# A change to a kernel

A Trainium2 kernel in raw Bass. Each change is traced through the code before it is run; then its result is given, and at the end why.

## The inputs

From the reference program:

~~~python
kernel_name = 'mk_perceiver_d2_seqx_r2_ca94e5'
~~~

The reference program's inputs, by name, type and shape:

~~~text
x: float32 [16, 64, 512]
ctx_1024: float32 [16, 512, 512]
mask_S2_ik0: int32 [512]
L0_xattn_qkv_w: float32 [1536, 512]
L0_xattn_proj_w: float32 [512, 512]
L0_xattn_proj_b: float32 [512]
L0_attn_Wq: float32 [512, 512]
L0_attn_bq: float32 [512]
L0_attn_Wk: float32 [512, 512]
L0_attn_bk: float32 [512]
L0_attn_Wv: float32 [512, 512]
L0_attn_bv: float32 [512]
L0_attn_Wp: float32 [32, 32]
L0_ffn_k0: bool [1024, 2048]
L0_ffn_k1: bool [2048, 2048]
L0_ffn_k2: bool [2048, 512]
L0_ffn_s0: float32 []
L0_ffn_s1: float32 []
L0_ffn_s2: float32 []
L1_xattn_Wq: float32 [512, 512]
L1_xattn_bq: float32 [512]
L1_xattn_Wk: float32 [512, 512]
L1_xattn_bk: float32 [512]
L1_xattn_Wv: float32 [512, 512]
L1_xattn_bv: float32 [512]
L1_attn_Wq: float32 [512, 1024]
L1_attn_bq: float32 [1024]
L1_attn_Wk: float32 [512, 1024]
L1_attn_bk: float32 [1024]
L1_attn_Wv: float32 [512, 1024]
L1_attn_bv: float32 [1024]
L1_attn_Wo: float32 [1024, 512]
L1_attn_bo: float32 [512]
L1_ffn_clip_x: float32 [1]
L1_ffn_clip_down: float32 [1]
L1_ffn_w_gate: float32 [1408, 512]
L1_ffn_w_up: float32 [1408, 512]
L1_ffn_w_down: float32 [512, 1408]
~~~

## The kernel

This version passes the check below. Parts that the changes do not touch are left out, as marked.

~~~python
from contextlib import ExitStack
import numpy as np
import concourse.bass as bass
from concourse import mybir
F32 = mybir.dt.float32
F32R = mybir.dt.float32r
F16 = mybir.dt.float16
BF16 = mybir.dt.bfloat16
U8 = mybir.dt.uint8
I32 = mybir.dt.int32
ALU = mybir.AluOpType
ACT = mybir.ActivationFunctionType
AX_X = mybir.AxisListType.X
P = 128
D = 512
KC = D // P
BATCH, SEQ = 16, 64
TOKENS = BATCH * SEQ
TILES = TOKENS // P
# ... lines 20 to 22 left out
QMAX = 127.0
ROUND = 1.5 * 2.0 ** 23
SIGN_SHIFTS = (2.0 ** -4, 2.0 ** -5)
class Core:
# ... lines 27 to 29 left out
    def sbuf(self, stack, name, shape, dtype=F32):
        return stack.enter_context(self.nc.sbuf_tensor(name, shape, dtype))
    def psum(self, stack, name, shape, dtype=F32):
        return stack.enter_context(self.nc.psum_tensor(name, shape, dtype))
    def sem(self, stack, name):
        s = self.nc.alloc_semaphore(name)
        self.sems.append(s)
        return s
# ... lines 38 to 57 left out
        sem = lambda n: core.sem(stack, f"{tag}_{n}")
        self.core, self.io, self.scale = core, io, scale
# ... lines 60 to 133 left out
def cross_attention(core, block, tag, front, qw_sb, kw_sb, m_hi, m_lo, ctx_rows, ctx_cols, qw, kw, vw, out_bias, scale, mask=None, proj=None,
                    biases=None, clip=None, x=None, identity=None, following=None, spare_weights=None, context=None, outputs=None, freed=None, successor=None):
    nc = core.nc
    xres, ident = core.xres, core.ident
# ... lines 138 to 140 left out
    with ExitStack() as st:
        sb = lambda n, s, d=F32: core.sbuf(st, f"{tag}_{n}", s, d)
        sem = lambda n: core.sem(st, f"{tag}_{n}")
# ... lines 144 to 189 left out
        bank = core.bank
        S_BANK = ET_BANK = AT_BANK = [0, 1]
# ... lines 192 to 433 left out
        def _(act):
# ... lines 435 to 439 left out
            def copy_queries(n, half):
# ... lines 441 to 443 left out
                else:
                    for a in range(2):
                        c = 2 * half + a
                        ins = act.activation(qT[:, c, :], bank[Q_BANK[half]][:, a * PT:(a + 1) * PT], ACT.Identity,
                                             bias=u_col[:, c:c + 1], scale=scale)
# ... lines 449 to 517 left out
        def _(dve):
# ... lines 519 to 530 left out
            def split_x(n):
                for s in range(2):
                    dve.wait_ge(xhi_ok, 2 * n + s + 1)
                    at = slice(s * P, (s + 1) * P)
# ... lines 535 to 648 left out
        def _(pool):
# ... lines 650 to 654 left out
            if biases is not None:
                pool.wait_ge(small_in, 16 * n_small)
                pool.memset(ones[:, :], 1.0).then_inc(prep, 1)
                for n, (mix, weights, by) in enumerate(((q_mix, qw_sb, bk_sb), (k_mix, kw_sb, bq_sb))):
                    for k in range(KC):
# ... lines 660 to 662 left out
                        part = term if k else mix
# ... lines 664 to 697 left out
class Rounding:
    def __init__(self, core, stack, io):
        nc = core.nc
        I = io["f1_wg"].shape[0]
        IC = I // P
        self.I, self.IC = I, IC
        counts = (IC, IC, KC)
        firsts = (0, IC, 2 * IC)
        maxima, steps, inverses = (core.sbuf(stack, f"f1_w_{n}", [P, sum(counts)]) for n in ("max", "step", "inv"))
# ... lines 707 to 719 left out
        for rows, cols, kept in ((io["f1_wg"], io["f1_wgT"], self.gate), (io["f1_wu"], io["f1_wuT"], self.up)):
# ... lines 721 to 734 left out
def head_attention(core, block, tag, heads, front, weights, x_done, sign_weights, sign_inputs, sign_scales):
    nc = core.nc
    xres, ident = core.xres, core.ident
    HD = D // heads
    PT = 2 * P
    PAIRS = heads // 2
    TURNS = TILES // 2
    FIRST = TURNS
    with ExitStack() as st:
        sb = lambda n, s, d=F32: core.sbuf(st, f"{tag}_{n}", s, d)
        sem = lambda n: core.sem(st, f"{tag}_{n}")
# ... lines 746 to 763 left out
        bank = core.bank
        K_BANK = [4, 5]
        Q_BANK = [0, 1]
        S_BANK = [[0, 1], [2, 3]]
# ... lines 768 to 812 left out
        def _(pe):
# ... lines 814 to 840 left out
            def scores(s, n):
                for g in (2 * n, 2 * n + 1):
                    cols = slice((g % 2) * 4 * SEQ, (g % 2 + 1) * 4 * SEQ)
# ... lines 844 to 902 left out
        def _(act):
# ... lines 904 to 908 left out
            def exponentials(i, s, n):
                act.wait_ge(max_ok, 4 * i + 2 * s + n + 1)
                for j in range(8):
                    h = 8 * n + j
                    ins = act.activation(e_sb[s][n][:, j * SEQ:(j + 1) * SEQ], bank[S_BANK[s][n]][:, j * SEQ:(j + 1) * SEQ], ACT.Exp,
                                         bias=nmax[s][:, h:h + 1], accum_out=total[s][:, h:h + 1])
# ... lines 915 to 917 left out
            def turn(i, first, last):
# ... lines 919 to 925 left out
                for g in range(2):
                    act.wait_ge(q_done, 2 * i + g + 1)
                    for a in range(2):
                        c = 2 * g + a
                        ins = act.activation(qT[:, c, :], bank[Q_BANK[g]][:, a * PT:(a + 1) * PT], ACT.Identity,
                                             bias=bq_col[:, c:c + 1])
# ... lines 932 to 955 left out
        def _(dve):
# ... lines 957 to 968 left out
            def split_x(n):
                for s in range(2):
                    dve.wait_ge(xhi_ok, 2 * (FIRST + n) + s + 1)
                    at = slice(s * P, (s + 1) * P)
# ... lines 973 to 993 left out
            def sign_scale_steps():
# ... lines 995 to 999 left out
                dve.tensor_scalar(sgn[:, 1:2], sgn[:, 1:2], -1.0, SIGN_SHIFTS[1], ALU.add, ALU.mult).then_inc(sc, 1)
                dve.tensor_tensor(s_abs[:, 0:2], s_abs[:, 0:2], scales_in[:, 0:2], ALU.max).then_inc(sc, 1)
                dve.wait_ge(sc, 5)
                dve.tensor_tensor(s_abs[:, 3:4], s_abs[:, 0:1], s_abs[:, 1:2], ALU.mult).then_inc(sc, 1)
                dve.wait_ge(sc, 6)
                dve.tensor_scalar(out_scale[:, :], s_abs[:, 3:4], scales_in[:, 2:3], 4.0 * 2.0 / (SIGN_SHIFTS[0] * SIGN_SHIFTS[1]),
                                  ALU.mult, ALU.mult).then_inc(sc, 1)
                dve.wait_ge(sc, 7)
            def turn(i, first, last):
# ... lines 1009 to 1020 left out
                dve.tensor_tensor(expanded[:, i, :], upper[:, i, :], lower[:, i, :], ALU.subtract).then_inc(sign_ok, 1)
# ... lines 1022 to 1026 left out
                if not first:
                    for s in range(2):
                        at = bass.ts(2 * i + s - 2, P)
                        dve.wait_ge(fhi_ok, 2 * i + s - 1)
                        dve.tensor_tensor(fT_lo[:, :, at], as_chunks(bank[F_BANK[s]][:, :]), fT_hi[:, :, at],
                                          ALU.subtract).then_inc(flo_ok, 1)
# ... lines 1033 to 1049 left out
                for s in range(2):
                    dve.memset(core.spare[:, 4 + s:5 + s], 0.0)
                    kept = core.stats[:, 2 * i + s, :] if last else fstats[:, s, :]
                    dve.bn_stats(kept, xres[:, 2 * i + s, :]).then_inc(next_stats, 1)
# ... lines 1054 to 1068 left out
        def _(pool):
            def rstd(n):
                pool.wait_ge(var_ok, 2 * (FIRST + n) + 2)
                pool.tensor_tensor(mv[:, :, 2], mv[:, :, 1], core.eps[:, 0:1].to_broadcast([P, 2]), ALU.add).then_inc(rstd_ok, 1)
                pool.wait_ge(rstd_ok, 2 * (FIRST + n) + 1)
                pool.tensor_tensor(mv[:, :, 3], mv[:, :, 2], core.minus_half[:, 0:1].to_broadcast([P, 2]), ALU.pow).then_inc(rstd_ok, 1)
            def normalise_signs(n, again):
                pool.wait_ge(fvar_ok, 2 * n + 2)
                pool.tensor_tensor(fmv[:, :, 2], fmv[:, :, 1], core.eps[:, 0:1].to_broadcast([P, 2]), ALU.add).then_inc(frstd_ok, 1)
                pool.wait_ge(frstd_ok, 2 * n + 1)
                pool.tensor_tensor(fmv[:, :, 3], fmv[:, :, 2], core.minus_half[:, 0:1].to_broadcast([P, 2]), ALU.pow).then_inc(frstd_ok, 1)
                pool.wait_ge(frstd_ok, 2 * n + 2)
                for s in range(2):
                    if again:
                        pool.wait_ge(fT_done, 2 * n + s - 1)
                    pool.tensor_scalar(fn[s][:, :], xres[:, 2 * n + s, :], fmv[:, s, 0:1], fmv[:, s, 3:4],
                                       ALU.subtract, ALU.mult).then_inc(fn_ok, 1)
# ... lines 1086 to 1088 left out
            def turn(i, first, last, again=True):
                if not first:
                    normalise_signs(i - 1, again)
                for s in range(2):
                    pool.wait_ge(xn_ok, 2 * (FIRST + i) + s + 1)
                    pool.tensor_tensor(xres[:, 2 * i + s, :], xres[:, 2 * i + s, :], out_bias[:, :], ALU.add).then_inc(xb_ok, 1)
# ... lines 1095 to 1101 left out
class RotaryFront:
    def __init__(self, core, tag, heads, io, scale):
        F = io["s1_wv"].shape[1]
# ... lines 1105 to 1108 left out
        self.heads, self.F, self.FC, self.NB, self.scale, self.tag = heads, F, FC, NB, scale, tag
# ... lines 1110 to 1148 left out
        sem = lambda n: core.sem(None, f"{tag}_{n}")
# ... lines 1150 to 1166 left out
        cols = lambda t, n: t[:, :, n * D:(n + 1) * D]
# ... lines 1168 to 1188 left out
    def split_lo(self, dve, n):
        _, raw, hi, lo = self.pieces[n]
        dve.wait_ge(self.hi_ok, n + 1)
        dve.tensor_tensor(lo, raw, hi.bitcast(F32), ALU.subtract).then_inc(self.lo_ok, 1)
    def scale_bias(self, dve):
        dve.wait_ge(self.small_in, 16 * self.N_SMALL)
        dve.tensor_scalar(self.bq_col[:, :], self.bq_col[:, :], self.scale, None, ALU.mult).then_inc(self.scaled_ok, 1)
# ... lines 1196 to 1205 left out
    def add_bias(self, pool, xres, row):
        pool.tensor_tensor(xres[:, row, :], xres[:, row, :], self.out_bias[:, :], ALU.add).then_inc(self.xb_ok, 1)
class FfnFront:
    def __init__(self, core, tag, weights, clips):
        self.core, self.weights, self.clips, self.tag = core, weights, clips, tag
        I, IC = weights.I, weights.IC
        HT = TOKENS // 2
        with ExitStack() as early:
            sb = lambda n, s, d=F32: core.sbuf(early, f"{tag}_{n}", s, d)
            self.gT = sb("gT", [P, KC, I], BF16)
            self.uT = sb("uT", [P, KC, I], BF16)
            self.dT = sb("dT", [P, IC, D], BF16)
            self.xT_q = sb("xT_q", [P, KC, TOKENS], BF16)
            self.d_row = sb("d_row", [P, D])
# ... lines 1220 to 1222 left out
            self.plus_round = sb("plus_round", [P, 1])
# ... lines 1224 to 1227 left out
            self.a_max = sb("a_max", [P, 2])
            self.a_all = sb("a_all", [P, 2])
            self.a_step = sb("a_step", [P, 2])
            self.a_inv = sb("a_inv", [P, 2])
            self.h_max = sb("h_max", [P, 2 * IC])
            sb("unused", [P, 1128])
            self.inner = sb("inner", [P, IC, TOKENS])
            self.y32 = [sb(f"y{n}", [P, D]) for n in range(2)]
            self.xT = sb("xT", [P, KC, TOKENS])
            sb("under_stats", [P, 24])
            self.xn = [sb(f"xn{n}", [P, D]) for n in range(6)]
            self.inner_q = sb("inner_q", [P, IC, TOKENS], BF16)
            self.silu = [sb(f"silu{n}", [P, HT]) for n in range(2)]
        self.bank = [core.bank[n] for n in (2, 3, 2, 3, 6, 7, 2, 3)]
    def open_semaphores(self):
        sem = lambda n: self.core.sem(None, f"{self.tag}_{n}")
# ... lines 1244 to 1254 left out
    def load(self, sp):
        sp.dma_start(self.clip_in[:, :], self.clips.partition_broadcast(P)).then_inc(self.clips_in, 16)
        sp.dma_start(self.gT[:, :, :], self.weights.gate).then_inc(self.gate_in, 16)
        sp.dma_start(self.uT[:, :, :], self.weights.up).then_inc(self.up_in, 16)
        sp.dma_start(self.d_row[:, :], self.weights.step_row.partition_broadcast(P)).then_inc(self.row_in, 16)
        sp.dma_start(self.dT[:, :, :], self.weights.down).then_inc(self.down_in, 16)
    def transpose(self, pe, t):
        pe.wait_ge(self.xn_ok, t + 1)
        if t in (2, 3):
            pe.wait_ge(self.xT_ok, t - 1)
        if t in (6, 7):
            pe.wait_ge(self.xT_ok, t - 3)
        for k in range(KC):
            mm = pe.transpose(self.bank[t][:, k * P:(k + 1) * P], self.xn[t % 6][:, k * P:(k + 1) * P], self.core.ident[:, :])
        mm.then_inc(self.xT_done, 1)
    def copy(self, act, t):
        act.wait_ge(self.xT_done, t + 1)
        act.copy(self.xT[:, :, t * P:(t + 1) * P], self.bank[t][:, :].rearrange("p (k n) -> p k n", k=KC)).then_inc(self.xT_ok, 1)
# ... lines 1273 to 1275 left out
    def variances(self, dve, first, last):
# ... lines 1277 to 1280 left out
        dve.tensor_scalar(self.var[:, first:last], self.mv[:, first:last, 1], LN_EPS, None, ALU.add).then_inc(self.var_ok, 1)
# ... lines 1282 to 1285 left out
    def normalise(self, dve, n, t):
# ... lines 1287 to 1289 left out
        dve.tensor_scalar(self.xn[t % 6][:, :], self.core.xres[:, t, :], self.mv[:, t, 0:1], self.rstd[:, t:t + 1],
                          ALU.subtract, ALU.mult).then_inc(self.xn_ok, 1)
        dve.wait_ge(self.xn_ok, t + 1)
        dve.tensor_reduce(self.a_rows[:, t:t + 1], self.xn[t % 6][:, :], AX_X, ALU.max, apply_absolute_value=True).then_inc(self.rowmax_ok, 1)
def rotary_attention(core, block, rot, front, x_done, scale, ffn, finished):
    xres, ident = core.xres, core.ident
    heads, F, NB, FC = rot.heads, rot.F, rot.NB, rot.FC
    HD = F // heads
# ... lines 1298 to 1301 left out
    HB = D // HD
    TURNS = TILES // 2
    AHEAD = TURNS
    with ExitStack() as st:
        sem = lambda n: core.sem(st, f"{rot.tag}_{n}")
# ... lines 1307 to 1315 left out
        bank = core.bank
        S_BANK = [[0, 1], [2, 3]]
# ... lines 1318 to 1355 left out
        ffn.open_semaphores()
# ... lines 1357 to 1361 left out
        def _(pe):
# ... lines 1363 to 1383 left out
            def project_values(s, banks):
                for n in banks:
                    cols = slice(n * D, (n + 1) * D)
# ... lines 1387 to 1391 left out
            def scores(i, s, groups):
                for g in groups:
                    at = bank[S_BANK[s][g // 2]]
                    cols = slice((g % 2) * 4 * SEQ, (g % 2 + 1) * 4 * SEQ)
# ... lines 1396 to 1412 left out
            def attend(i, s):
                pe.wait_ge(att_ok, NB * (2 * i + s + 1))
                pe.wait_ge(v_ok, 2 * i + s + 1)
                for n in range(2):
                    pe.wait_ge(pT_ok, 4 * i + 2 * s + n + 1)
                    for j in range(4):
                        m = 4 * n + j
                        cols = slice(2 * m % HB * HD, (2 * m % HB + 2) * HD)
# ... lines 1421 to 1486 left out
        def _(act):
# ... lines 1488 to 1491 left out
            def turn(i, first, last=False):
                for m, (done, read, col, by) in enumerate(((k_done, k_read, bk_col, 1.0), (q_done, q_read, bq_col, scale))):
                    for g in range(GROUPS):
# ... lines 1495 to 1497 left out
                        for a in range(2):
                            c = g + GROUPS * a
                            ins = act.activation(pair[:, a, :], bank[PROJ_BANK[g]][:, a * PT:(a + 1) * PT], ACT.Identity,
                                                 bias=col[:, c:c + 1], scale=by)
# ... lines 1502 to 1514 left out
                for s in range(2):
                    for n in range(2):
                        act.wait_ge(max_ok, 4 * i + 2 * s + n + 1)
                        for j in range(8):
                            h = 8 * n + j
                            ins = act.activation(e_sb[n][:, j * SEQ:(j + 1) * SEQ], bank[S_BANK[s][n]][:, j * SEQ:(j + 1) * SEQ], ACT.Exp,
                                                 bias=nmax[s][:, h:h + 1], accum_out=total[s][:, h:h + 1])
# ... lines 1522 to 1541 left out
        def _(dve):
            def layernorm(first, n):
                for s in range(2):
                    dve.bn_stats(stats[:, s, :], xres[:, first + s, :]).then_inc(stats_ok, 1)
# ... lines 1546 to 1550 left out
                for s in range(2):
                    dve.tensor_scalar(xn[s][:, :], xres[:, first + s, :], mv[:, s, 0:1], mv[:, s, 3:4],
                                      ALU.subtract, ALU.mult).then_inc(xn_ok, 1)
            def split_x(n):
                for s in range(2):
                    dve.wait_ge(xhi_ok, 2 * n + s + 1)
                    at = slice(s * P, (s + 1) * P)
                    dve.tensor_tensor(xT_lo[:, :, at], as_chunks(bank[X_BANK[s]][:, :]),
                                      xT_hi[:, :, at].bitcast(F32), ALU.subtract).then_inc(xlo_ok, 1)
# ... lines 1560 to 1573 left out
            def negative_maxima(i, s, n):
                dve.wait_ge(s_done, 8 * i + 4 * s + 2 * n + 2)
                dve.tensor_reduce(nmax[s][:, 8 * n:8 * n + 8], bank[S_BANK[s][n]][:, :].rearrange("p (j k) -> p j k", j=8),
                                  AX_X, ALU.max, negate=True).then_inc(max_ok, 1)
            def normalise(i, s):
# ... lines 1579 to 1582 left out
                for n in range(NB):
                    dve.tensor_tensor(att[:, n * D:(n + 1) * D].rearrange("p (h e) -> p h e", e=HD),
                                      bank[AV_BANK[n]][:, :].rearrange("p (h e) -> p h e", e=HD),
                                      total[s][:, HB * n:HB * (n + 1)].rearrange("p (h o) -> p h o", o=1).to_broadcast([P, HB, HD]),
                                      ALU.mult).then_inc(att_ok, 1)
            def split_outputs(i, s):
                for n in range(NB):
                    dve.wait_ge(aT_ok, NB * (2 * i + s) + n + 1)
                    ins = dve.tensor_tensor(aT_lo[:, 4 * n:4 * n + 4, :], as_chunks(bank[AT_BANK[s][n]][:, :]),
                                            aT_hi[:, 4 * n:4 * n + 4, :].bitcast(F32), ALU.subtract)
                ins.then_inc(alo_ok, 1)
            def add_to_x(i, s):
                dve.wait_ge(y_done, 2 * i + s + 1)
                dve.wait_ge(xb_ok, 2 * i + s + 1)
                dve.tensor_tensor(xres[:, 2 * i + s, :], bank[s][:, :], xres[:, 2 * i + s, :], ALU.add).then_inc(x_ok, 1)
            def row_statistics(i, s):
                dve.wait_ge(x_ok, 2 * i + s + 2)
                dve.memset(core.spare[:, 4 + s:5 + s], 0.0)
                dve.bn_stats(core.stats[:, 2 * i + s, :], xres[:, 2 * i + s, :]).then_inc(next_stats, 1)
            def turn(i, first, last=False):
                next_first = (2 * i + 2) % TILES
                table = lambda n: tables[:, n:n + 1, :].to_broadcast([P, 8, SEQ])
                flat = lambda ap: ap.rearrange("p a (t n) -> p (a t) n", n=SEQ)
                def spread_keys(s, g):
                    if 4 * s + g >= 2:
                        dve.wait_ge(s_done, 8 * i + 4 * s + g - 1)
                    for a in range(AB):
                        ins = dve.tensor_tensor(
                            k_diag[g % 2][:, a, :, :].rearrange("p b (j n) -> p b j n", j=4),
                            kT[:, g, a, s * P:(s + 1) * P].rearrange("p (b o n) -> p b o n", o=1, n=SEQ).to_broadcast([P, 2, 4, SEQ]),
                            spread[:, :].rearrange("p (b j o) -> p b j o", b=1, o=1).to_broadcast([P, 2, 4, SEQ]), ALU.mult)
                    ins.then_inc(kd_ok, 1)
                for n in range(2 * GROUPS):
# ... lines 1616 to 1620 left out
                    for t in range(2):
                        ins = dve.tensor_tensor(flat(prods[t]), flat(pair[:, :, :]), table(t), ALU.mult)
# ... lines 1623 to 1636 left out
                if last:
                    dve.memset(ffn.plus_round[:, :], ROUND).then_inc(ffn.set_ok, 1)
                    dve.wait_ge(next_stats, 2 * i)
                    ffn.variances(dve, 0, 2 * i)
# ... lines 1641 to 1643 left out
                if last:
                    ffn.normalise(dve, 0, 0)
                    ffn.normalise(dve, 0, 1)
# ... lines 1647 to 1653 left out
                if last:
                    for t in range(2, 2 * i):
                        ffn.normalise(dve, 0, t)
                add_to_x(i, 0)
                if last:
                    row_statistics(i, 0)
                    dve.wait_ge(next_stats, 2 * i + 1)
                    ffn.variances(dve, 2 * i, 2 * i + 1)
                split_outputs(i, 1)
                if last:
                    ffn.normalise(dve, 1, 2 * i)
# ... lines 1665 to 1672 left out
            ffn.variances(dve, TILES - 1, TILES)
            ffn.normalise(dve, 2, TILES - 1)
        @block.gpsimd
        def _(pool):
            def rstd(n):
                pool.wait_ge(var_ok, 2 * n + 2)
                pool.tensor_tensor(mv[:, :, 2], mv[:, :, 1], core.eps[:, 0:1].to_broadcast([P, 2]), ALU.add).then_inc(rstd_ok, 1)
                pool.wait_ge(rstd_ok, 2 * n + 1)
                pool.tensor_tensor(mv[:, :, 3], mv[:, :, 2], core.minus_half[:, 0:1].to_broadcast([P, 2]), ALU.pow).then_inc(rstd_ok, 1)
            def turn(i, first, last=False):
                for s in range(2):
                    if not first:
                        pool.wait_ge(xn_ok, 2 * (i + AHEAD) + s + 1)
                        rot.add_bias(pool, xres, 2 * i + s)
                for n in range(2 * GROUPS):
                    dst = (kT if n < GROUPS else qT)[:, n % GROUPS, :, :]
                    pool.wait_ge(prod_ok, 8 * i + n + 1)
                    pool.tensor_tensor(dst[:, 0, :], prods[0][:, 0, :], prods[1][:, 1, :], ALU.subtract)
                    pool.tensor_tensor(dst[:, 1, :], prods[1][:, 0, :], prods[0][:, 1, :], ALU.add).then_inc(rope_ok, 1)
                if first:
                    rot.split_lo(pool, 3 * NB)
                if last:
                    ffn.roots(pool, 0, 0, TILES - 2)
                    ffn.roots(pool, 1, TILES - 2, TILES - 1)
                    ffn.roots(pool, 2, TILES - 1, TILES)
# ... lines 1698 to 1703 left out
def sign_mlp(core, block, tag, w0_sb, bits, xT_hi, xT_lo, w1, w2, sgn, out_scale, bits_read, finished, rounding):
    nc = core.nc
    xres, ident = core.xres, core.ident
    H = w1.shape[0] * P
    HC = H // P
    HALVES = 2
    HT = TOKENS // HALVES
    RAW = KC
    PART_TURNS = tuple((2 * n, 2 * n + 1) for n in range(13)) + ((26,), (), ())
    with ExitStack() as st:
        sb = lambda n, s, d=F32: core.sbuf(st, f"{tag}_{n}", s, d)
        sem = lambda n: core.sem(st, f"{tag}_{n}")
# ... lines 1716 to 1718 left out
        a_hi = sb("a_hi", [P, HC, HT], F16)
        a_lo = sb("a_lo", [P, HC, HT], F16)
# ... lines 1721 to 1726 left out
        b_hi = sb("b_hi", [P, HC, HT], F16)
        b_lo = sb("b_lo", [P, HC, HT], F16)
        act32 = [sb(f"act{n}", [P, HT]) for n in range(2)]
# ... lines 1730 to 1732 left out
        x_bank, h_bank, y_bank = core.bank[0:2], core.bank[2:4], core.bank[4:6]
# ... lines 1734 to 1766 left out
        def _(sp):
# ... lines 1768 to 1797 left out
            for n, (m, a) in enumerate(parts):
                part = matrices[m]["parts"][a]
                if a == 0:
                    if n:
                        sp.wait_ge(scaled_ok, n)
                    sp.dma_start(inv_row[:, 0:part["span"]], rounding.inverse_row[m].partition_broadcast(P)).then_inc(inv_in, 16)
                if n >= 2:
                    sp.wait_ge(rounded_ok, 2 * (n - 1))
                sp.dma_start(raw_part[n % 2][:, 0:part["width"]], part["src"]).then_inc(part_in[n % 2], 16)
# ... lines 1807 to 1816 left out
        def _(pe):
# ... lines 1818 to 1823 left out
            def hidden(first, k_chunks, weights, hi, lo, cols):
                with pe.Fori(0, HC // 2) as i:
                    for s in range(2):
# ... lines 1827 to 1829 left out
                        for n, part in enumerate((hi, lo)):
                            for k in range(k_chunks):
                                if k_chunks == HC:
                                    await_part(n, k, first)
                                mm = pe.matmul(h_bank[s][:, :], weights(2 * i + s, k), part[:, k, cols],
                                               start=(n == 0 and k == 0), stop=(n == 1 and k == k_chunks - 1))
                        mm.then_inc(h_done, 1)
            def transpose_last():
                for s in range(2):
                    pe.wait_ge(xn_ok, s + 1)
                    for k in range(KC):
                        mm = pe.transpose(x_bank[s][:, k * P:(k + 1) * P], xn[s][:, k * P:(k + 1) * P], ident[:, :])
                    mm.then_inc(xT_done, 1)
            for half in range(HALVES):
# ... lines 1844 to 1846 left out
                hidden(2 * half * HC, KC, lambda f, k: w0_sb[:, k, bass.ts(f, P)], xT_hi, xT_lo, slice(half * HT, (half + 1) * HT))
                if half == 0:
                    transpose_last()
                hidden((2 * half + 1) * HC, HC, lambda f, k: w1_sb[:, f, k, :], a_hi, a_lo, slice(0, HT))
                if half == 0:
                    pe.wait_ge(w2_ok, W2_RAW)
                for t in range(HT // P):
                    pe.wait_ge(y_read, half * (HT // P) + t + 1)
                    for n, part in enumerate((b_hi, b_lo)):
                        for k in range(HC):
                            if t == 0:
                                await_part(n, k, (2 * half + 2) * HC)
                            mm = pe.matmul(y_bank[t % 2][:, :], part[:, k, t * P:(t + 1) * P], w2_sb[:, k, :],
# ... lines 1860 to 1862 left out
        def _(act):
            act.preload_act_table(ACT.Relu)
            for layer in range(2 * HALVES):
                if layer == 1:
                    for s in range(2):
                        act.wait_ge(xT_done, s + 1)
                        act.copy(xT_hi[:, :, (TILES - 2 + s) * P:(TILES - 1 + s) * P],
                                 x_bank[s][:, :].rearrange("p (k n) -> p k n", k=KC)).then_inc(xhi_ok, 1)
                with act.Fori(0, HC // 2) as i:
                    for s in range(2):
                        act.wait_ge(h_done, layer * HC + 2 * i + s + 1)
                        act.wait_ge(hlo_ok, layer * HC + 2 * i + s + 1)
                        act.activation(act32[s][:, :], h_bank[s][:, :], ACT.Relu, scale=sgn[:, layer % 2:layer % 2 + 1]).then_inc(h_read, 1)
        @block.vector
        def _(dve):
# ... lines 1878 to 1880 left out
            for s in range(2):
                dve.tensor_scalar(xn[s][:, :], xres[:, TILES - 2 + s, :], mv[:, s, 0:1], rstd[:, s:s + 1],
                                  ALU.subtract, ALU.mult).then_inc(xn_ok, 1)
            def split_last():
                for s in range(2):
                    dve.wait_ge(xhi_ok, s + 1)
                    at = slice((TILES - 2 + s) * P, (TILES - 1 + s) * P)
                    dve.tensor_tensor(xT_lo[:, :, at], x_bank[s][:, :].rearrange("p (k n) -> p k n", k=KC), xT_hi[:, :, at],
                                      ALU.subtract).then_inc(xlo_ok, 1)
            def row_maxima(which):
                for n in which:
                    m, c = rows[n]
                    dve.wait_ge(row_in[n % RAW], 16 * (n // RAW + 1))
                    dve.tensor_reduce(w_max[m][:, c:c + 1], row_slots[n % RAW][:, :], AX_X, ALU.max, apply_absolute_value=True).then_inc(wmax_ok, 1)
            def long_maximum(c):
                dve.wait_ge(long_in, 16 * (c + 1))
                dve.tensor_reduce(w_max[2][:, c:c + 1], long_slot[:, :], AX_X, ALU.max, apply_absolute_value=True).then_inc(lmax_ok, 1)
            def weight_steps():
                dve.wait_ge(wmax_ok, len(rows))
                dve.wait_ge(lmax_ok, LONG)
                dve.tensor_scalar(rounding.all_step, rounding.all_max, 1.0 / QMAX, None, ALU.mult).then_inc(wstep_ok, 1)
# ... lines 1902 to 1904 left out
            def round_part(n):
# ... lines 1906 to 1910 left out
                dve.tensor_tensor(raw_cols, raw_cols, inv_row[:, matrices[m]["parts"][a]["at"]], ALU.mult).then_inc(scaled_ok, 1)
                dve.wait_ge(scaled_ok, n + 1)
                dve.tensor_scalar(raw_cols, raw_cols, ROUND, None, ALU.add).then_inc(rounded_ok, 1)
# ... lines 1914 to 1916 left out
                dve.tensor_scalar(out_cols, raw_cols, ROUND, None, ALU.subtract).then_inc(rounded_ok, 1)
            def split_hidden(first, n, s, hi, lo):
# ... lines 1919 to 1921 left out
                dve.tensor_tensor(lo[:, n, :], act32[s][:, :], hi[:, n, :], ALU.subtract).then_inc(hlo_ok, 1)
            for half in range(HALVES):
                for layer in range(2):
# ... lines 1925 to 1928 left out
                    if layer == 1:
                        for n in range(HC):
                            split_hidden(first, n, n % 2, hi, lo)
                            if half == 1:
                                for part in PART_TURNS[n]:
                                    round_part(part)
# ... lines 1935 to 1944 left out
                for t in range(HT // P):
                    dve.wait_ge(y_done, half * (HT // P) + t + 1)
                    tile = half * (HT // P) + t
                    dve.scalar_tensor_tensor(xres[:, tile, :], y_bank[t % 2][:, :], out_scale[:, 0:1], xres[:, tile, :],
                                             ALU.mult, ALU.add).then_inc(y_read, 1)
            dve.wait_ge(y_read, TILES + 2)
        @block.gpsimd
        def _(pool):
            pool.memset(core.spare[:, 1:2], 0.0).then_inc(h_read, 2)
            pool.memset(core.spare[:, 2:3], 0.0).then_inc(y_read, 2)
            pool.memset(core.spare[:, 3:4], 0.0).then_inc(hlo_ok, 2)
            pool.wait_ge(var_ok, 2)
            pool.tensor_tensor(var[:, :], mv[:, :, 1], core.eps[:, 0:1].to_broadcast([P, 2]), ALU.add).then_inc(rstd_ok, 1)
            pool.wait_ge(rstd_ok, 1)
            pool.tensor_tensor(rstd[:, :], var[:, :], core.minus_half[:, 0:1].to_broadcast([P, 2]), ALU.pow).then_inc(rstd_ok, 1)
            for f in range(HC):
                if f < 4:
                    pool.wait_ge(h_done, 4 * f + 3)
                else:
                    pool.wait_ge(h_done, HC + f - 3)
                pool.wait_ge(raw_in[f % RAW], 16 * (f // RAW + 1))
                pool.tensor_scalar(w1_sb[:, f, :, :], raw[f % RAW].rearrange("p (k f) -> p k f", k=HC), 2.0, -1.0,
                                   ALU.mult, ALU.add).then_inc(w1_ok, 1)
            nc.clear_and_free_semaphores(finished)
            for n in range(W2_RAW):
                pool.wait_ge(raw_in[n], 16 * (HC // RAW + 1))
                k = H // D
                pool.tensor_scalar(w2_sb[:, k * n:k * n + k, :], raw[n].rearrange("p (k f) -> p k f", k=k), 2.0, -1.0,
                                   ALU.mult, ALU.add).then_inc(w2_ok, 1)
        return {"weights": (h_done, 3 * HC), "context": (h_done, 4 * HC), "rest": (y_read, TILES + 2)}
def quantized_ffn(core, block, ffn, out):
# ... lines 1976 to 1992 stand in the diff
        xq_ok = sem("xq_ok")
        steps_ok = sem("steps_ok")
        g_done = sem("g_done")
        silu_ok = sem("silu_ok")
        h_ok = sem("h_ok")
        hmax_ok = sem("hmax_ok")
        hr_a = sem("hr_a")
        hr_b = sem("hr_b")
# ... lines 2001 to 2015 stand in the diff
                for s in range(HALVES):
                    if i:
                        pe.wait_ge(h_ok, 2 * (i - 1) + s + 1)
                    for w, bank in ((gT, g_bank), (uT, u_bank)):
                        for k in range(KC):
# ... lines 2021 to 2026 stand in the diff
                for s in range(HALVES):
                    for k in range(KC):
                        pe.wait_ge(xq_ok, KC * s + k + 1)
# ... lines 2030 to 2047 stand in the diff
            act.wait_ge(astep_ok, 2)
            act.wait_ge(xT_ok, TILES)
            for s in range(HALVES):
                for k in range(KC):
                    at = slice(s * HT, (s + 1) * HT)
                    act.activation(xT[:, k, at], xT[:, k, at], ACT.Identity, bias=plus_round[:, 0:1], scale=a_inv[:, 0:1]).then_inc(xr_a, 1)
            act.wait_ge(steps_ok, 2)
            for i in range(IC):
                for s in range(HALVES):
# ... lines 2057 to 2071 stand in the diff
                dve.reciprocal(a_inv[:, n:n + 1], a_step[:, n:n + 1]).then_inc(astep_ok, 1)
                dve.wait_ge(astep_ok, 2 * n + 2)
            activation_step(0)
            for n in range(HALVES * KC):
                k, at = n % KC, slice(n // KC * HT, (n // KC + 1) * HT)
                dve.wait_ge(xr_a, n + 1)
                dve.tensor_scalar(xT_q[:, k, at], xT[:, k, at], ROUND - QMAX - 1.0, ROUND, ALU.max, ALU.subtract).then_inc(xr_b, 1)
                dve.wait_ge(xr_b, n + 1)
                dve.tensor_scalar(xT_q[:, k, at], xT_q[:, k, at], QMAX, None, ALU.min).then_inc(xq_ok, 1)
                if n == KC - 1:
# ... lines 2082 to 2127 stand in the diff
        core.xres = core.sbuf(stack, "xres", [P, TILES, D])
        core.ident = core.sbuf(stack, "ident", [P, P])
        core.minus_half = core.sbuf(stack, "minus_half", [P, 1])
        core.eps = core.sbuf(stack, "eps", [P, 1])
        core.stats = core.sbuf(stack, "stats", [P, TILES, 6])
        core.spare = core.sbuf(stack, "spare", [P, 8])
        core.bank = [core.psum(stack, f"bank{n}", [P, D]) for n in range(8)]
        core.identity_b = io["identity_b"]
        core.spread = io["spread"]
        rows = lambda w: w.rearrange("(c p) n -> p c n", p=P)
        rounding = Rounding(core, stack, io)
        sign_stack = ExitStack()
        phases = ExitStack()
        with ExitStack() as queries_weights:
            shared = lambda n, s, d=F32: core.sbuf(queries_weights, n, s, d)
            wqT = shared("s0_wqT", [P, KC, D])
            with ExitStack() as early:
                cT0 = core.sbuf(early, "x0_cT0", [P, 2, KC, CTX])
                wk_raw, wv_raw, qw, kw = (core.sbuf(early, n, [P, KC, D]) for n in ("s0_wk_raw", "s0_wv_raw", "x0_qw", "x0_kw"))
            wk_hi, wq_hi, wk_lo, wv_lo = (shared(f"s0_{n}", [P, KC, D], F32R) for n in ("wk_hi", "wq_hi", "wk_lo", "wv_lo"))
            spare_weights = [shared(f"x0_{n}", [P, KC, D], F32R) for n in ("v_hi", "p_hi")]
            m_hi, m_lo = (shared(f"x0_{n}", [P, KC, D], F32R) for n in ("m_hi", "m_lo"))
            front = Front(core, queries_weights, "x0")
            weights = HeadWeights(core, queries_weights, "s0", m_hi, m_lo, wqT, wk_raw, wv_raw, wk_hi, wq_hi, wk_lo, wv_lo, io, 32 ** -0.5)
            context_stack = ExitStack()
            context = [[cT0, core.sbuf(context_stack, "x0_cT1", [P, 2, KC, CTX])],
                       [core.sbuf(context_stack, f"x0_cN{s}", [P, 2, MC, D]) for s in range(2)]]
# ... lines 2155 to 2163 left out
            sign_inputs = tuple(sign_stack.enter_context(nc.sbuf_tensor(f"f0_{n}", [P, KC, TOKENS], F16, side="right"))
# ... lines 2165 to 2170 left out
        finished, core.sems = core.sems, []
        freed = sign_mlp(core, block, "f0", w0, upper, *sign_inputs, io["f0_w1"], io["f0_w2"], sgn, out_scale, bits_read, finished, rounding)
        sign_stack.close()
        mlp_finished, core.sems = core.sems, []
        ffn = FfnFront(core, "f1", rounding, io["f1_clips"])
        rotary = RotaryFront(core, "s1", 16, io, 64 ** -0.5)
        with ExitStack() as st:
# ... lines 2178 to 2191 left out
            rotary_attention(core, block, rotary, front, (x_done, TILES + 2), rotary.scale, ffn, mlp_finished)
        quantized_ffn(core, block, ffn, io["out"])
        phases.close()
def layout(inp):
# ... lines 2196 to 2205 left out
    io = {
        "x": c(np.asarray(inp["x"]).reshape(TOKENS, D)),
# ... lines 2208 to 2245 left out
def kernel(**inputs):
# ... lines 2247 to 2250 left out
    io = {n: nc.dram_tensor(f"in_{n}_dram", a.shape, mybir.dt.from_np(a.dtype), kind="ExternalInput").ap() for n, a in arrays.items()}
    io["out"] = nc.dram_tensor(OUT, (TOKENS, D), F32, kind="ExternalOutput").ap()
# ... lines 2253 to 2255 left out
~~~

## The check

Each version is built for the chip and then run in the instruction-level simulator with its race detector on. The run must end, and the outputs must be finite and agree with the reference within bounds. A version can fail by a data race, a semaphore race, a deadlock, NaN or inf, wrong values, a read of memory that it has not written, or a refusal by the build. The simulator fills memory that was never written with NaN and refuses most reads of bytes that still belong to an earlier tile.

## Change 1, to the kernel above

~~~diff
--- before.py
+++ after.py
@@ -1976,17 +1976,25 @@
     xres, weights = core.xres, ffn.weights
     IC = weights.IC
     HALVES, HT = 2, TOKENS // 2
+    FIRST = (0, 3, 7, IC)
+    PIECES = [(0, slice(a, b)) for a, b in zip(FIRST, FIRST[1:])] + [(t, slice(0, IC)) for t in range(1, TILES)]
+    ADDED = TILES - 2
+    HD = D // 2
     with ExitStack() as st:
         sem = lambda n: core.sem(st, f"{ffn.tag}_{n}")
-        xT, inner, inner_q, y32, gT, uT, dT, d_row, xT_q, silu = (ffn.xT, ffn.inner, ffn.inner_q, ffn.y32, ffn.gT, ffn.uT, ffn.dT, ffn.d_row,
+        xT, inner, inner_q, gT, uT, dT, d_row, xT_q, silu = (ffn.xT, ffn.inner, ffn.inner_q, ffn.gT, ffn.uT, ffn.dT, ffn.d_row,
                                                                   ffn.xT_q, ffn.silu)
         plus_round, clip_s, steps, a_rows, a_max, a_all, a_step, a_inv, h_max = (ffn.plus_round, ffn.clip_s, ffn.steps, ffn.a_rows, ffn.a_max,
                                                                                  ffn.a_all, ffn.a_step, ffn.a_inv, ffn.h_max)
+        flat = xT[:, :, :].rearrange("p k n -> p (k n)")
+        y32 = [flat[:, t * D:(t + 1) * D] for t in range(TILES)]
+        half_bank = [core.bank[3], core.bank[0]]
         x_bank, g_bank, u_bank = core.bank[2:4], core.bank[4:6], core.bank[6:8]
         gate_in, up_in, down_in, row_in = ffn.gate_in, ffn.up_in, ffn.down_in, ffn.row_in
         xT_ok, clip_ok, set_ok, rowmax_ok = ffn.xT_ok, ffn.clip_ok, ffn.set_ok, ffn.rowmax_ok
         amax_ok = sem("amax_ok")
         all_ok = sem("all_ok")
+        spread_done = sem("spread_done")
         astep_ok = sem("astep_ok")
         xr_a = sem("xr_a")
         xr_b = sem("xr_b")
@@ -2001,15 +2009,26 @@
         hq_ok = sem("hq_ok")
         y_done = sem("y_done")
         y_ok = sem("y_ok")
+        half_done = sem("half_done")
+        half_ok = sem("half_ok")
+        last_stored = sem("last_stored")
         sum_ok = sem("sum_ok")
+        rows_stored = [sem(f"rows_stored{t}") for t in range(ADDED)]
         stored = sem("stored")
         @block.sync
         def _(sp):
             out_v = out.rearrange("(t p) d -> t p d", p=P)
-            for t in range(TILES):
-                sp.wait_ge(sum_ok, t + 1)
-                sp.dma_start(out_v[t, :, :], xres[:, t, :]).then_inc(stored, 16)
-            sp.wait_ge(stored, 16 * TILES)
+            sp.wait_ge(xr_a, 1)
+            for t in range(ADDED):
+                sp.dma_start(out_v[t, :, :], xres[:, t, :]).then_inc(rows_stored[t], 16)
+            sp.wait_ge(sum_ok, 1)
+            sp.dma_start(out_v[ADDED, :, :], xres[:, ADDED, :]).then_inc(last_stored, 16)
+            for n in range(2):
+                cols = slice(n * HD, (n + 1) * HD)
+                sp.wait_ge(sum_ok, n + 2)
+                sp.dma_start(out_v[ADDED + 1, :, cols], xres[:, ADDED + 1, cols]).then_inc(last_stored, 16)
+            sp.wait_ge(last_stored, 16 * 3)
+            sp.wait_ge(stored, 16 * ADDED)
         @block.tensor
         def _(pe):
             def gate_and_up(i):
@@ -2021,6 +2040,9 @@
                             mm = pe.matmul(bank[s][:, :], w[:, k, i * P:(i + 1) * P],
                                            xT_q[:, k, s * HT:(s + 1) * HT], start=(k == 0), stop=(k == KC - 1))
                     mm.then_inc(g_done, 1)
+            def spread_maxima(n):
+                pe.wait_ge(amax_ok, n + 1)
+                pe.transpose(core.bank[0][:, n * P:(n + 1) * P], a_max[:, n:n + 1].to_broadcast([P, P]), core.ident[:, :]).then_inc(spread_done, 1)
             def first_gate_and_up():
                 pe.wait_ge(gate_in, 16)
                 pe.wait_ge(up_in, 16)
@@ -2030,18 +2052,30 @@
                         for w, bank in ((gT, g_bank), (uT, u_bank)):
                             mm = pe.matmul(bank[s][:, :], w[:, k, 0:P], xT_q[:, k, s * HT:(s + 1) * HT], start=(k == 0), stop=(k == KC - 1))
                     mm.then_inc(g_done, 1)
+            spread_maxima(0)
             first_gate_and_up()
             for i in range(1, IC):
                 gate_and_up(i)
+            spread_maxima(1)
             pe.wait_ge(down_in, 16)
-            for t in range(TILES):
-                pe.wait_ge(hq_ok, t + 1)
+            for t in range(TILES - 1):
+                if t:
+                    pe.wait_ge(hq_ok, len(FIRST) - 1 + t)
                 if t >= 2:
                     pe.wait_ge(y_ok, t - 1)
                 for k in range(IC):
+                    if t == 0 and k in FIRST:
+                        pe.wait_ge(hq_ok, FIRST.index(k) + 1)
                     mm = pe.matmul(x_bank[t % 2][:, :], inner_q[:, k, t * P:(t + 1) * P], dT[:, k, :],
                                    start=(k == 0), stop=(k == IC - 1))
                 mm.then_inc(y_done, 1)
+            pe.wait_ge(hq_ok, len(PIECES))
+            pe.wait_ge(y_ok, TILES - 2)
+            for n in range(2):
+                for k in range(IC):
+                    mm = pe.matmul(half_bank[n][:, 0:HD], inner_q[:, k, TOKENS - P:TOKENS], dT[:, k, n * HD:(n + 1) * HD],
+                                   start=(k == 0), stop=(k == IC - 1))
+                mm.then_inc(half_done, 1)
         @block.scalar
         def _(act):
             act.wait_ge(set_ok, 1)
@@ -2057,15 +2091,17 @@
                     act.wait_ge(g_done, 2 * i + s + 1)
                     act.activation(silu[s][:, :], g_bank[s][:, :], ACT.Silu, scale=steps[0][:, i:i + 1]).then_inc(silu_ok, 1)
             act.wait_ge(astep_ok, 4)
-            for t in range(TILES):
-                at = slice(t * P, (t + 1) * P)
-                act.activation(inner[:, :, at], inner[:, :, at], ACT.Identity, bias=plus_round[:, 0:1], scale=a_inv[:, 1:2]).then_inc(hr_a, 1)
+            for t, chunks in PIECES:
+                part = inner[:, chunks, t * P:(t + 1) * P]
+                act.activation(part, part, ACT.Identity, bias=plus_round[:, 0:1], scale=a_inv[:, 1:2]).then_inc(hr_a, 1)
         @block.vector
         def _(dve):
             dve.wait_ge(rowmax_ok, TILES)
             dve.tensor_reduce(a_max[:, 0:1], a_rows[:, :], AX_X, ALU.max).then_inc(amax_ok, 1)
             def activation_step(n):
                 dve.wait_ge(clip_ok, 1)
+                dve.wait_ge(spread_done, n + 1)
+                dve.tensor_reduce(a_all[:, n:n + 1], core.bank[0][:, n * P:(n + 1) * P], AX_X, ALU.max).then_inc(all_ok, 1)
                 dve.wait_ge(all_ok, n + 1)
                 dve.scalar_tensor_tensor(a_step[:, n:n + 1], clip_s[:, n:n + 1], 1.0 / QMAX, a_all[:, n:n + 1], ALU.mult, ALU.mult).then_inc(astep_ok, 1)
                 dve.wait_ge(astep_ok, 2 * n + 1)
@@ -2082,46 +2118,57 @@
                     for m in range(2):
                         dve.tensor_scalar(steps[m][:, :], weights.w_step[m], a_step[:, 0:1], None, ALU.mult).then_inc(steps_ok, 1)
             dve.wait_ge(steps_ok, 2)
-            for i in range(IC):
-                for s in range(HALVES):
-                    dve.wait_ge(silu_ok, 2 * i + s + 1)
-                    dve.scalar_tensor_tensor(inner[:, i, s * HT:(s + 1) * HT], u_bank[s][:, :], steps[1][:, i:i + 1], silu[s][:, :],
-                                             ALU.mult, ALU.mult).then_inc(h_ok, 1)
-                for s in range(HALVES):
-                    dve.wait_ge(h_ok, 2 * i + s + 1)
-                    dve.tensor_reduce(h_max[:, 2 * i + s:2 * i + s + 1], inner[:, i, s * HT:(s + 1) * HT], AX_X, ALU.max,
-                                      apply_absolute_value=True).then_inc(hmax_ok, 1)
+            def multiply(i, s):
+                dve.wait_ge(silu_ok, 2 * i + s + 1)
+                dve.scalar_tensor_tensor(inner[:, i, s * HT:(s + 1) * HT], u_bank[s][:, :], steps[1][:, i:i + 1], silu[s][:, :],
+                                         ALU.mult, ALU.mult).then_inc(h_ok, 1)
+            def maximum(i, s):
+                dve.wait_ge(h_ok, 2 * i + s + 1)
+                dve.tensor_reduce(h_max[:, 2 * i + s:2 * i + s + 1], inner[:, i, s * HT:(s + 1) * HT], AX_X, ALU.max,
+                                  apply_absolute_value=True).then_inc(hmax_ok, 1)
+            for i in range(IC - 1):
+                multiply(i, 0)
+                multiply(i, 1)
+                maximum(i, 0)
+                maximum(i, 1)
+            for s in range(HALVES):
+                multiply(IC - 1, s)
+                maximum(IC - 1, s)
             dve.wait_ge(hmax_ok, HALVES * IC)
             dve.tensor_reduce(a_max[:, 1:2], h_max[:, :], AX_X, ALU.max).then_inc(amax_ok, 1)
             activation_step(1)
             def scale_outputs(t):
                 dve.wait_ge(y_done, t + 1)
-                if t >= 2:
-                    dve.wait_ge(sum_ok, t - 1)
-                dve.scalar_tensor_tensor(y32[t % 2][:, :], x_bank[t % 2][:, :], a_step[:, 1:2], d_row[:, :], ALU.mult, ALU.mult).then_inc(y_ok, 1)
+                dve.scalar_tensor_tensor(y32[t], x_bank[t % 2][:, :], a_step[:, 1:2], d_row[:, :], ALU.mult, ALU.mult).then_inc(y_ok, 1)
+            def scale_half(n):
+                cols = slice(n * HD, (n + 1) * HD)
+                dve.wait_ge(half_done, n + 1)
+                dve.scalar_tensor_tensor(y32[TILES - 1][:, cols], half_bank[n][:, 0:HD], a_step[:, 1:2], d_row[:, cols],
+                                         ALU.mult, ALU.mult).then_inc(half_ok, 1)
+                dve.wait_ge(half_ok, n + 1)
+                dve.tensor_tensor(xres[:, TILES - 1, cols], xres[:, TILES - 1, cols], y32[TILES - 1][:, cols], ALU.add).then_inc(sum_ok, 1)
             dve.wait_ge(row_in, 16)
-            for t in range(TILES):
+            for n, (t, chunks) in enumerate(PIECES):
                 at = slice(t * P, (t + 1) * P)
-                dve.wait_ge(hr_a, t + 1)
-                dve.tensor_scalar(inner_q[:, :, at], inner[:, :, at], ROUND - QMAX - 1.0, ROUND, ALU.max, ALU.subtract).then_inc(hr_b, 1)
-                dve.wait_ge(hr_b, t + 1)
-                dve.tensor_scalar(inner_q[:, :, at], inner_q[:, :, at], QMAX, None, ALU.min).then_inc(hq_ok, 1)
+                part, rounded = inner[:, chunks, at], inner_q[:, chunks, at]
+                dve.wait_ge(hr_a, n + 1)
+                dve.tensor_scalar(rounded, part, ROUND - QMAX - 1.0, ROUND, ALU.max, ALU.subtract).then_inc(hr_b, 1)
+                dve.wait_ge(hr_b, n + 1)
+                dve.tensor_scalar(rounded, rounded, QMAX, None, ALU.min).then_inc(hq_ok, 1)
                 if t >= 2:
                     scale_outputs(t - 2)
-            for t in range(TILES - 2, TILES):
-                scale_outputs(t)
+            scale_outputs(ADDED)
+            dve.wait_ge(y_ok, ADDED + 1)
+            dve.tensor_tensor(xres[:, ADDED, :], xres[:, ADDED, :], y32[ADDED], ALU.add).then_inc(sum_ok, 1)
+            for n in range(2):
+                scale_half(n)
         @block.gpsimd
         def _(pool):
-            def all_partitions(n):
-                pool.wait_ge(amax_ok, n + 1)
-                pool.partition_all_reduce(a_all[:, n:n + 1], a_max[:, n:n + 1], P, bass.bass_isa.ReduceOp.max).then_inc(all_ok, 1)
-            all_partitions(0)
-            all_partitions(1)
-            def add_outputs(t):
+            out_v = out.rearrange("(t p) d -> t p d", p=P)
+            for t in range(ADDED):
+                pool.wait_ge(rows_stored[t], 16)
                 pool.wait_ge(y_ok, t + 1)
-                pool.tensor_tensor(xres[:, t, :], xres[:, t, :], y32[t % 2][:, :], ALU.add).then_inc(sum_ok, 1)
-            for t in range(TILES):
-                add_outputs(t)
+                pool.dma_start(out_v[t, :, :], y32[t], accum_op=ALU.add).then_inc(stored, 16)
 def program(nc, io):
     with ExitStack() as stack:
         core = Core(nc)
~~~

### Trace

1. The diff, hunk by hunk.
- Hunk 1: adds `FIRST`, `PIECES`, `ADDED` = 6, `HD` = 256. `y32` becomes eight [128, 512] views of `xT` flattened. `half_bank` = banks 3 and 0. Adds semaphore `spread_done`.
- Hunk 2: adds `half_done`, `half_ok`, `last_stored`, six `rows_stored`. SP stores `xres` tiles 0–5 after `xr_a` ≥ 1, tile 6 after `sum_ok` 1, tile 7 in halves after `sum_ok` 2 and 3.
- Hunk 3: `spread_maxima(n)` transposes a broadcast `a_max` column into bank 0, columns n·128 onward.
- Hunk 4: PE calls it twice, waits on `hq_ok` per piece, runs tiles 0–6, then two half-width groups for tile 7.
- Hunk 5: ACT rounds `inner` per piece. DVE reduces bank 0 into `a_all`.
- Hunk 6: the multiply/maximum order changes, and DVE adds tiles 6 and 7. Pool's reduce and adds go, replaced by six accumulating DMAs into `out`.

2. Pieces. The line that fills `io["f1_wg"]`, from which IC's value comes, is left out. With IC > 7 there are 3 + 7 = 10 pieces: n = 0, 1, 2 cover tile 0, and piece n = 2 + t covers tile t. For t = 0, PE waits `hq_ok` 1, 2, 3 at k = 0, 3, 7. For t = 1, `len(FIRST) - 1 + t` = 4 and tile 1 is piece 3, whose count is 4. For t = 6 the wait is 9 (piece 8). The halves wait 10, which DVE reaches. The counts agree.

3. `y32` over `xT`. `flat` has KC·TOKENS = 4096 columns = 8·512. Can `y32[t]` overwrite `xT` while it is still read? The last readers are DVE's `tensor_scalar(xT_q, xT, ...)`, each followed by `dve.wait_ge(xr_b, n + 1)`, and ACT's in-place rounding, waited through `xr_a`. All of these precede `scale_outputs`. Each tile has its own view, so dropping `wait_ge(sum_ok, t - 1)` leaves no reuse. Each view is written by `scale_outputs` or `scale_half` before it is read.

4. Early store of `xres` 0–5. Is `xres` final when `xr_a` ≥ 1? ACT first waits `xT_ok` ≥ 8. `copy(t)` waits `xT_done`, `transpose(t)` waits `xn_ok`, and `normalise` reads `xres[:, t, :]` after variances that follow `next_stats`, which follow `add_to_x`. The chain orders the residual writes before the stores. Nothing writes tiles 0–5 afterwards, since Pool's adds are gone.

5. Accumulating DMAs. The Trainium skill, "DMA: Bandwidth & Descriptors", states that accumulation belongs to the GpSimd queue, and that an accumulate must wait for any earlier DMA on the same bytes. It also warns that a semaphore shared by in-flight DMAs can pass early. Here `pool.wait_ge(rows_stored[t], 16)` uses one semaphore per tile, and `y_ok` ≥ t + 1 covers the source. `stored` is waited only at its full 96, and `last_stored` only at 48. Source and destination are both fp32, and the six destinations are disjoint from tiles 6 and 7.

6. `spread_maxima`, value. The input is [128, 128] with row p equal to `a_max[p]`. Its transpose holds all 128 maxima along the free axis of every partition, and the max reduce yields the global maximum. The output is fp32 into PSUM with an fp32 identity, as in `FfnFront.transpose`. A zero step along the free axis keeps dim 0 as the partition step. The Trainium skill does not say that TensorE refuses such an operand, so a refusal cannot be shown or excluded from the printed lines.

7. Bank 0 at `spread_maxima(0)`. In `rotary_attention`, bank 0 is among others `S_BANK[0][0]`, and last `bank[s]` of `add_to_x(i, 0)`. PE waits `amax_ok` ≥ 1, incremented by a DVE reduce after `rowmax_ok` ≥ 8. The DVE read of bank 0 in `add_to_x(3, 0)` is waited by `row_statistics` (`x_ok` ≥ 2i + s + 2), ahead of the tile 6 and 7 normalisations. ACT's exponentials on bank 0 feed the attention output behind `y_done`, which `add_to_x` waits. `ffn.bank` uses only banks 2, 3, 6, 7. Bank 0 is free at this point.

8. Bank 0 afterwards. DVE reads columns 0–127 after `spread_done` ≥ 1 and waits `all_ok` ≥ 1. `spread_maxima(1)` waits `amax_ok` ≥ 2, incremented later on DVE, so the write to columns 128–255 follows that read. `half_bank[1]` writes columns 0–255 after `hq_ok` ≥ 10, long after `all_ok` ≥ 2. Each half group starts with `start=(k == 0)`, and no group is left open in bank 0.

9. Bank 3 for half 0. Tiles 1, 3, 5 use `x_bank[1]` = bank 3. Tile 5's read is the sixth `y_ok` increment, and PE waits `y_ok` ≥ `TILES - 2` = 6. Tile 6 sits in bank 2, which DVE reads while PE writes bank 3. DVE reads bank 3 after `half_done` 1 while PE writes bank 0, so the banks differ at every overlap.

10. Cycles. PE's first act is `spread_maxima(0)`, needing `amax_ok` 1, which DVE gives before waiting `spread_done`. `spread_maxima(1)` follows all gate matmuls, and `amax_ok` 2 needs only `g_done` from those. In the piece loop DVE calls `scale_outputs(t - 2)` for t = 2..7, giving tiles 0–5. At t = 2, `y_done` 1 needs `hq_ok` 3, already given. PE tile 2 needs `hq_ok` 5 and `y_ok` 1, both issued in that trip. At t = 7, `scale_outputs(5)` needs `y_done` 6, whose matmuls need `hq_ok` 8 and `y_ok` 4. Tile 6 needs `hq_ok` 9 and `y_ok` 5. No wait depends on a later instruction.

11. Same-engine reads on DVE. `a_all` is waited by `all_ok`. `maximum` waits `h_ok`, whose order stays 2i + s + 1 for the last trip: multiply(IC−1, 0), maximum, multiply(IC−1, 1), maximum. `hmax_ok` keeps reaching 2·IC. The tile 6 add waits `y_ok` ≥ 7, and each half add waits `half_ok` ≥ n + 1. `sum_ok` counts 1 for tile 6 and 2, 3 for the halves, matching SP's waits of 1 and n + 2. All three increments come from DVE alone.

12. Removed waits. Pool's `amax_ok` waits move to PE, and its `y_ok` wait stays. `all_ok` now has DVE as its only writer. The new semaphores number ten; the total cannot be formed, and SBUF does not grow. ACT pieces touch disjoint slices of `inner`.

13. Weighing. Counts, banks and DRAM order all close on printed lines. The riskiest new access is the accumulate into `out_v[t]` over SP's store, closed by `pool.wait_ge(rows_stored[t], 16)`. The open point is the broadcast operand of the transpose, for which no refusal is shown. The version should pass.

Verdict before the run: it passes the check (chance of passing: 77 in 100).

### Result

The version passed the check. It also gave the right result on a Trainium2 chip.

## Why change 1 passed

A near version failed with a semaphore race:

~~~text
SemaphoreRace: SP (I-7636) increments semaphore 225:f1_stored from 96 to 112 and is not ordered after Pool (I-8282)'s wait for it >= 96, which can be met by Pool (I-8253) (incremented it to 16), Pool (I-8256) (incremented it to 32), Pool (I-8259) (incremented it to 48), Pool (I-8262) (incremented it to 64), Pool (I-8265) (incremented it to 80), Pool (I-8268) (incremented it to 96) and also by Pool (I-8256) (incremented it to 32), Pool (I-8259) (incremented it to 48), Pool (I-8262) (incremented it to 64), Pool (I-8265) (incremented it to 80), Pool (I-8268) (incremented it to 96) and this update: on hardware the wait may pass after either.
~~~

From that version to this one:

~~~diff
--- before.py
+++ after.py
@@ -2012,4 +2012,5 @@
         half_done = sem("half_done")
         half_ok = sem("half_ok")
+        last_stored = sem("last_stored")
         sum_ok = sem("sum_ok")
         rows_stored = [sem(f"rows_stored{t}") for t in range(ADDED)]
@@ -2022,10 +2023,11 @@
                 sp.dma_start(out_v[t, :, :], xres[:, t, :]).then_inc(rows_stored[t], 16)
             sp.wait_ge(sum_ok, 1)
-            sp.dma_start(out_v[ADDED, :, :], xres[:, ADDED, :]).then_inc(stored, 16)
+            sp.dma_start(out_v[ADDED, :, :], xres[:, ADDED, :]).then_inc(last_stored, 16)
             for n in range(2):
                 cols = slice(n * HD, (n + 1) * HD)
                 sp.wait_ge(sum_ok, n + 2)
-                sp.dma_start(out_v[ADDED + 1, :, cols], xres[:, ADDED + 1, cols]).then_inc(stored, 16)
-            sp.wait_ge(stored, 16 * (TILES + 1))
+                sp.dma_start(out_v[ADDED + 1, :, cols], xres[:, ADDED + 1, cols]).then_inc(last_stored, 16)
+            sp.wait_ge(last_stored, 16 * 3)
+            sp.wait_ge(stored, 16 * ADDED)
         @block.tensor
         def _(pe):
@@ -2156,8 +2158,7 @@
                 if t >= 2:
                     scale_outputs(t - 2)
-            for t in (ADDED, ):
-                scale_outputs(t)
-                dve.wait_ge(y_ok, t + 1)
-                dve.tensor_tensor(xres[:, t, :], xres[:, t, :], y32[t], ALU.add).then_inc(sum_ok, 1)
+            scale_outputs(ADDED)
+            dve.wait_ge(y_ok, ADDED + 1)
+            dve.tensor_tensor(xres[:, ADDED, :], xres[:, ADDED, :], y32[ADDED], ALU.add).then_inc(sum_ok, 1)
             for n in range(2):
                 scale_half(n)
~~~

The easiest place to break was the completion count of the output stores, which now come from two queues. Pool's six accumulating DMAs increment `stored` by 16 each, 96 in total. SP's three late stores go to their own semaphore, `last_stored`, waited at `16 * 3` = 48. So `stored` has only Pool's DMAs as writers, and 96 is reached only when all six have landed.

In the near version SP's three stores also did `then_inc(stored, 16)`, for a total of 144. The message names a Pool wait for `stored` ≥ 96, which no printed Pool line writes. An SP increment, I-7636, likely the tile `ADDED` store, is ordered neither after that wait nor after the six increments it counts. Five Pool completions plus that increment also make 96, with one accumulate still in flight. The rule comes from the message, and the Trainium skill, "DMA: Bandwidth & Descriptors", agrees: DMAs in flight on one semaphore can fill each other's count, and only the full count means all data landed.

The other exposed access, the accumulate over SP's early store of `out_v[t]`, is ordered by `pool.wait_ge(rows_stored[t], 16)`, one semaphore per tile.

The trace in hindsight. Step 5 decided it: per-tile `rows_stored` waits, `stored` waited at its full 96 and `last_stored` at 48. It did not see the Pool wait on `stored` ≥ 96 that the near message names, which is not printed; that wait is also the full count here. Step 6's doubt is settled: the broadcast transpose operand built and gave the right result on the chip. Step 12's unformed semaphore total is settled by the build. Step 2 assumed IC > 7; steps 4 and 7 leaned on left-out waits in `variances`, `normalise` and the attention turns.

To carry over. When output stores are split between the SP and Pool queues, check that each wait on a completion semaphore is at its full total, or that every increment it does not count is ordered after the wait or after the increments it counts. An accumulating DMA also needs a wait on the full completion of the earlier DMA to the same bytes.
